# Pre-norm two-layer graph network: tanh hops, then rank-decayed neighbour sum

A Trainium2 kernel in Tile, and a series of changes to it. Each change is traced through the code, then its result is given.

`sweep1` streams the adjacency matrix in block pairs through ring buffers and `code` tiles not yet filled: TensorE aggregates the features for the first hop, while VectorE and ScalarE turn non-zero entries into one-byte neighbour counts in the `code` tiles. `finish_row` and `finish_last` complete hop one for each chunk of 1024 nodes, and `settle` later corrects the codes with the `after` totals. `sweep2` reloads only the blocks that hop two still needs; `finish_x2` runs in sections through `chain` and produces high and low feature halves in `feats`. `convert` expands codes to power-of-two weights in buffers taken from `spaces`, and `layer1` multiplies 128 units of weights with those features. A model clock kept in Python picks the emission order under `tc.manual_schedule()`, and Tile supplies semaphores and slots, many of which are reused by tag.

## The reference

~~~python
import numpy as np
import jax
import jax.numpy as jnp
def _softmax(x, axis=-1):
    return jax.nn.softmax(x, axis=axis)
def _gelu(x):
    return jax.nn.gelu(x, approximate=True)
def _silu(x):
    return jax.nn.silu(x)
def _sigmoid(x):
    return jax.nn.sigmoid(x)
def _layernorm(x, axis=-1, eps=1e-5):
    m = jnp.mean(x, axis=axis, keepdims=True)
    v = jnp.var(x, axis=axis, keepdims=True)
    return (x - m) / jnp.sqrt(v + eps)
def _scatter_add(tgt, idx, src, axis=0):
    return tgt.at[idx].add(src)
def _segment_sum(src, seg, n):
    return jax.ops.segment_sum(src, seg, n)
kernel_name = 'mk_adj_preln_d2_adj_64_726b22'
def setup_inputs(seed: int = 0):
    np.random.seed(seed)
    _w = jnp.asarray
    def _rec_inputs():
        import jax
        import jax.numpy as jnp
        _gk = jax.random.key(seed)
        x = -0.000929 + 1 * jax.random.normal(jax.random.fold_in(_gk, 1), (4096, 64), jnp.float32)
        _a = jax.random.bernoulli(jax.random.fold_in(_gk, 2), 0.0078125, (4096, 4096))
        _a = jnp.logical_or(_a, jnp.eye(4096, dtype=bool))
        _af = _a.astype(jnp.float32)
        _af = _af * jax.random.uniform(jax.random.fold_in(_gk, 3), (4096, 4096), jnp.float32, 0.05, 1)
        adj = _af
        return x, adj
    x, adj = _rec_inputs()
    def _L0_gnn_setup():
        import jax, jax.numpy as jnp
        import numpy as np
        HOP = 2
        N = 16384
        HIDDEN = 64
        key = jax.random.key(seed)
        k1, k2, k3 = jax.random.split(key, 3)
        user_embs = jax.random.normal(k1, (N, HIDDEN), dtype=jnp.float32)
        adj = jax.random.uniform(k2, (N, N), dtype=jnp.float32)
        limit = float(np.sqrt(6.0 / (2 * HIDDEN + HIDDEN)))
        W = jax.random.uniform(k3, (HOP, 2 * HIDDEN, HIDDEN), dtype=jnp.float32, minval=-limit, maxval=limit)
        return {'user_embs': user_embs, 'adj': adj, 'W': W}
    _L0_gnn_all = _L0_gnn_setup()
    _L0_gnn_in = {k: v for k, v in _L0_gnn_all.items() if k in ('W', )}
    del _L0_gnn_all
    def _L1_gnn_setup():
        import jax, jax.numpy as jnp
        import numpy as np
        N, D_IN, D_OUT = (8192, 64, 64)
        MAX_NEIGH = 100
        DECAY = 0.5
        key = jax.random.key(seed)
        k1, k2, k3, k4 = jax.random.split(key, 4)
        stdv = 1.0 / np.sqrt(D_OUT)
        inputs = {'input': jax.random.normal(k1, (N, D_IN), dtype=jnp.float32), 'adj': jax.random.randint(k2, (N, N), 0, 2).astype(jnp.float32), 'weight': jax.random.uniform(k3, (D_IN, D_OUT), minval=-stdv, maxval=stdv, dtype=jnp.float32), 'bias': jax.random.uniform(k4, (D_OUT,), minval=-stdv, maxval=stdv, dtype=jnp.float32)}
        return inputs
    _L1_gnn_all = _L1_gnn_setup()
    _L1_gnn_in = {k: v for k, v in _L1_gnn_all.items() if k in ('weight', 'bias', )}
    del _L1_gnn_all
    return {
        "x": x,
        "adj": adj,
        "L0_gnn_W": _L0_gnn_in["W"],
        "L1_gnn_weight": _L1_gnn_in["weight"],
        "L1_gnn_bias": _L1_gnn_in["bias"],
    }
def reference(x, adj, L0_gnn_W, L1_gnn_weight, L1_gnn_bias):
    import jax
    import jax.numpy as jnp
    def _L0_gnn_ref(user_embs, adj, W):
        import jax, jax.numpy as jnp
        import numpy as np
        HOP = 2
        N = 16384
        HIDDEN = 64
        x = user_embs
        for k in range(HOP):
            agg = adj @ x
            x = jnp.tanh(jnp.concatenate([agg, x], axis=1) @ W[k])
        return x
    def _L1_gnn_ref(input, adj, weight, bias):
        import jax, jax.numpy as jnp
        import numpy as np
        N, D_IN, D_OUT = (8192, 64, 64)
        MAX_NEIGH = 100
        DECAY = 0.5
        support = input @ weight
        mask = (adj != 0).astype(support.dtype)
        rank = jnp.cumsum(mask, axis=1)
        deg = rank[:, -1:]
        k = jnp.minimum(deg, float(MAX_NEIGH))
        pos = rank - (deg - k)
        w = mask * jnp.where(pos > 0, DECAY ** (k - pos), 0.0)
        out = w @ support + bias
        return out
    h = jnp.maximum(_layernorm(x, axis=-1), 0.0)
    x = x + _L0_gnn_ref(h, adj, L0_gnn_W)
    h = jnp.maximum(_layernorm(x, axis=-1), 0.0)
    x = x + _L1_gnn_ref(h, adj, L1_gnn_weight, L1_gnn_bias)
    return x
~~~

## The kernel

This version passes the check below.

~~~python
from contextlib import ExitStack
from functools import partial
import concourse.bass as bass
import concourse.tile as tile
from concourse import mybir
from concourse._compat import with_exitstack
F32 = mybir.dt.float32
BF16 = mybir.dt.bfloat16
F32R = mybir.dt.float32r
U32 = mybir.dt.uint32
U16 = mybir.dt.uint16
U8 = mybir.dt.uint8
I8 = mybir.dt.int8
AF = mybir.ActivationFunctionType
ALU = mybir.AluOpType
AX = mybir.AxisListType
P = 128
K = 100
LOW = 138
SCALE = float(2 ** (LOW - K))
LN2 = 0.6931471805599453
EPS = 1e-5
FLAG = 128
FULL = 127
ZERO = FLAG + FULL - 1 - K
ONE = float(2**23)
@with_exitstack
def gnn_kernel(
    ctx: ExitStack,
    tc: tile.TileContext,
    x: bass.AP,
    adjA: bass.AP,
    weights: bass.AP,
    out: bass.AP,
):
    nc = tc.nc
    D = x.shape[-1]
    N = out.shape[0]
    HOPS = 2
    NB = N // P
    CB = 8
    NCH = NB // CB
    CW = CB * P
    C = 512
    NC = CW // C
    TC = C // P
    RING = 6
    MARGIN = 9
    HB = NB // 2
    assert K + HB <= FULL
    ctx.enter_context(tc.manual_schedule())
    cpool = ctx.enter_context(tc.tile_pool(name="cpool", bufs=1))
    tpool = ctx.enter_context(tc.tile_pool(name="tpool", bufs=5))
    spool = ctx.enter_context(tc.tile_pool(name="spool", bufs=2))
    pacc = ctx.enter_context(tc.tile_pool(name="pacc", bufs=2, space=bass.MemoryType.PSUM))
    plow = ctx.enter_context(tc.tile_pool(name="plow", bufs=2, space=bass.MemoryType.PSUM))
    pone = ctx.enter_context(tc.tile_pool(name="pone", bufs=1, space=bass.MemoryType.PSUM))
    def place(shape, dtype, tag, name):
        return cpool.tile(shape, dtype, tag=tag, name=name)
    code = [[place([P, CB, CW], U8, f"code{g}{J}", "codes") for J in range(NCH)] for g in range(NCH)]
    hxs = [place([P, CB, 2 * D], F32, f"hx{q}", "hx") for q in range(NCH)]
    at = lambda b: hxs[b // CB][:, b % CB, :]
    code_at = lambda g, b: code[g][b // CB][:, b % CB, :]
    pre1 = cpool.tile([P, NB, D], F32, name="pre1")
    ring = [place([P, 2, CW], F32, f"ring{k}", "ring") for k in range(RING // 2)]
    mbuf = place([P, 2, 2, CW], U8, "mbuf", "mbuf")
    after = [place([P, N], U8, f"after{h}", "after") for h in range(2)]
    cnt = place([P, 2, 2, C], U16, "cnt", "cnt")
    places = [[v, 10**6, -1] for v in ring]
    for J in range(NCH):
        for j in range(NB // CB):
            v = code[J][j].rearrange("p b i -> p (b i)").bitcast(F32)
            v = v.rearrange("p (s i) -> p s i", i=CW)
            places.append([v, J * NB // 2 + (NB - CB * (j + 1)) // 2, -1])
    cnts = [[cnt[:, i, h] for h in range(2)] for i in range(2)]
    ov = out.rearrange("(p b) d -> p b d", b=NB)
    chunk = lambda q: slice(q * CB, (q + 1) * CB)
    flat = lambda ap: ap.rearrange("p b d -> p (b d)")
    def tmp(shape=None, dtype=F32, name="tmp"):
        return tpool.tile(shape or [P, C], dtype, tag="tmp", name=name)
    def one(name="one"):
        return pone.tile([P, C], F32, tag="one", name=name)
    def sums_of(name):
        return (
            pacc.tile([P, NC, C], F32, tag="acc", name=name),
            plow.tile([P, C], F32, tag="low", name=name + "_low"),
        )
    def two(name="two"):
        return pone.tile([P, C], F32, tag="two", name=name)
    def load_x(q):
        nc.sync.dma_start(pre1[:, chunk(q), :], x[q])
    wb = cpool.tile([P, HOPS * 2 + 2, D], F32, name="wb")
    wa = wb[:, HOPS * 2, :]
    bias_b = wb[:, HOPS * 2 + 1, :]
    wz = cpool.tile([P, 2, HOPS, 2, D], F32, name="wz")
    w0 = wb[:, 0, :]
    def load_weights():
        nc.sync.dma_start(wb, weights)
        for h in range(2):
            rows = slice(h * D, (h + 1) * D)
            nc.gpsimd.tensor_copy(
                wz[rows, h], wb[rows, : HOPS * 2].rearrange("p (k a) e -> p k a e", a=2)
            )
        nc.gpsimd.tensor_copy(both_w[:, 1, :].rearrange("p (h e) -> p h e", h=2), wz[:, :, 1, 1, :])
    warm = spool.tile([P, 1], F32, tag="warm", name="warm")
    nc.vector.memset(warm, 0.0)
    nc.scalar.activation(warm, warm, AF.Square)
    nc.vector.memset(wz, 0.0)
    diff = tmp([P, P], name="diff")
    nc.gpsimd.iota(
        diff, pattern=[[1, P]], base=0, channel_multiplier=-1,
        allow_small_or_imprecise_dtypes=True,
    )
    both_w = cpool.tile([P, 2, P], F32, name="both_w")
    ident = both_w[:, 0, :]
    nc.vector.tensor_scalar(ident, diff, 0.0, None, op0=ALU.is_equal)
    tri = cpool.tile([P, P], BF16, name="tri")
    nc.vector.tensor_scalar(tri, diff, 0.0, -1.0, op0=ALU.is_lt, op1=ALU.mult)
    off = cpool.tile([P, 1], F32, name="off")
    nc.vector.tensor_scalar(off, diff[:, P - 1 : P], float(2 * FULL), None, op0=ALU.mult)
    zero = cpool.tile([P, 1], F32, name="zero")
    nc.vector.memset(zero, -(ZERO + LOW) * LN2 - 5e-5)
    half = cpool.tile([P, CB], F32, name="half")
    nc.vector.memset(half, -0.5)
    def ln_relu(dst, src, scale=1.0):
        nb = src.shape[1]
        wide = lambda ap: ap[:, :, None].to_broadcast([P, nb, D])
        s1 = spool.tile([P, CB], F32, tag="s1", name="s1")[:, :nb]
        s2 = spool.tile([P, CB], F32, tag="s2", name="s2")[:, :nb]
        xc = tmp([P, CB, D], name="xc")[:, :nb]
        sq = tmp([P, CB, D], name="sq")[:, :nb]
        nc.vector.tensor_reduce(s1, src, axis=AX.X, op=ALU.add)
        nc.vector.scalar_tensor_tensor(xc, wide(s1), -1.0 / D, src, op0=ALU.mult, op1=ALU.add)
        nc.scalar.activation(sq, xc, AF.Square)
        yield
        nc.vector.tensor_reduce(s2, sq, axis=AX.X, op=ALU.add)
        nc.vector.tensor_scalar(s2, s2, scale**-2 / D, scale**-2 * EPS, op0=ALU.mult, op1=ALU.add)
        nc.gpsimd.tensor_tensor(s2, s2, half[:, :nb], op=ALU.pow)
        yield
        dst = xc if dst is None else dst
        nc.vector.scalar_tensor_tensor(dst, xc, 0.0, wide(s2), op0=ALU.max, op1=ALU.mult)
        return dst
    by_t = lambda ap: ap.rearrange("q (u p v) -> q u v p", u=2, v=2)
    def paired(po, terms):
        for n, (w, v) in enumerate(terms):
            for c in range(NC):
                nc.tensor.matmul(
                    po[c * D : (c + 1) * D, :], w(c), v(c),
                    start=n == 0, stop=n == len(terms) - 1,
                )
    def x1_of(po, I, terms):
        paired(po, terms + [(lambda c: wz[:, c, 0, 1], lambda c: flat(pre1[:, chunk(I), :]))])
        x1T = tmp(name="x1T")
        nc.scalar.activation(x1T, po, AF.Tanh)
        return x1T
    as_nodes = lambda ap: ap.rearrange("p (c t) e -> p t c e", c=NC)
    def mark_on_act(I, b, a):
        for r in range(2):
            m = code_at(I, b - r)
            sign = m.bitcast(I8)
            nc.scalar.activation(sign, a[:, r], AF.Sign)
            nc.scalar.activation(m, sign, AF.Square, scale=float((FLAG - 1 + 0.25) ** 0.5))
    def count_pair(I, b, a, marked):
        cnt = cnts[I % 2][b // HB]
        marks = [code_at(I, b - r) for r in range(2)]
        if not marked:
            m = mbuf[:, b // 2 % 2]
            nc.vector.tensor_scalar(
                m, a, 0.0, float(FLAG - 1), op0=ALU.not_equal, op1=ALU.mult
            )
            marks = [m[:, r] for r in range(2)]
        for r in range(2):
            q = code_at(I, b - r).bitcast(U16)
            if (b - r) % HB == HB - 1:
                nc.vector.tensor_scalar(
                    q, marks[r].bitcast(U16), float(FULL * 257), None, op0=ALU.add
                )
            else:
                nc.vector.tensor_tensor(q, marks[r].bitcast(U16), cnt, op=ALU.add)
            nc.vector.tensor_scalar(cnt, q, 0x7F7F, None, op0=ALU.bitwise_and)
    fused = lambda I, b: b < CB * I
    def agg_pair(acc, src, a, first, last):
        for c in range(NC):
            nc.tensor.matmul(
                acc[c * D : (c + 1) * D, :], src, a[:, c * C : (c + 1) * C],
                start=first, stop=last,
            )
    steps = []
    def step():
        while steps:
            try:
                next(steps[0])
                return
            except StopIteration:
                steps.pop(0)
    def features_T(I):
        pt = (two if I % 2 else one)(name="ph")
        for t in range(TC):
            for c in range(NC):
                nc.tensor.matmul(
                    pt[c * D : (c + 1) * D, t * P : (t + 1) * P],
                    hxs[I][:, c * TC + t, :D], ident, start=True, stop=True, skip_group_check=True,
                )
        nc.scalar.copy(
            by_t(flat(pre1[:, chunk(I), :])), pt.rearrange("q (u v p) -> q u v p", u=2, v=2)
        )
    def totals(I, both, tot):
        nc.vector.tensor_tensor(both.bitcast(U16), cnts[I % 2][0], cnts[I % 2][1], op=ALU.add)
        nc.scalar.copy(tot, both)
    def set_after(I, tot, banks):
        cols = slice(I * CW, (I + 1) * CW)
        for c, pb in enumerate(banks):
            nc.tensor.matmul(pb, tri, tot[:, c * C : (c + 1) * C], start=True, stop=True)
        for c, pb in enumerate(banks):
            nc.vector.tensor_scalar(
                after[1][:, cols][:, c * C : (c + 1) * C], pb, off, float(K), op0=ALU.add, op1=ALU.min
            )
        early = after[0][:, cols]
        nc.vector.tensor_scalar(
            early.bitcast(U16), cnts[I % 2][1], -1.0, float(FULL * 257), op0=ALU.mult, op1=ALU.add
        )
        nc.vector.tensor_tensor(
            early.bitcast(U16), early.bitcast(U16), after[1][:, cols].bitcast(U16), op=ALU.add
        )
        nc.vector.tensor_scalar(early, early, float(K), None, op0=ALU.min)
    def x1_and_share(I, x1T, Fx):
        banks = [one(name="pt"), two(name="pt")]
        v = by_t(x1T)
        for h, pt in enumerate(banks):
            pt = pt.rearrange("p (t w q) -> p t w q", t=2, w=2)
            if Fx is not None:
                f = by_t(Fx)
                for t in range(2):
                    nc.tensor.matmul(
                        pt[:, t, 1, :].rearrange("p (c e) -> p c e", c=NC), f[:, h, t, :], wz[:, :, 1, 0, :],
                        start=t == 0, stop=False, skip_group_check=True,
                    )
            for t in range(2):
                nc.tensor.matmul(
                    pt[:, t, :, :], v[:, h, t, :], both_w,
                    start=Fx is None and t == 0, stop=True, skip_group_check=True,
                )
        return banks
    def halves_of(banks, w):
        for h, pt in enumerate(banks):
            yield h, pt.rearrange("p (t w c e) -> p t w c e", t=2, w=2, c=NC)[:, :, w]
    def take(dst, banks, w):
        for h, pt in halves_of(banks, w):
            nc.scalar.copy(as_nodes(dst)[:, 2 * h : 2 * h + 2], pt)
    def finish_row(I, acc, held):
        if I:
            T = [tmp(name="T") for _ in range(NC)]
            for c in range(NC):
                nc.scalar.copy(T[c][:D], acc[0][:D, c, :])
                nc.scalar.copy(T[c][D:], acc[1][c * D : (c + 1) * D])
            Fx = tmp(name="Fx")
            for c in range(NC):
                nc.scalar.copy(Fx[c * D : (c + 1) * D], acc[0][D:, c, :])
            terms = [(lambda c: w0, lambda c: T[c])]
        else:
            S = tmp(name="S")
            nc.scalar.copy(S, acc[1])
            Fx = None
            terms = [(lambda c: wz[:, c, 0, 0], lambda c: S)]
        tot = tmp([P, CW], BF16, name="tot")
        totals(I, tmp([P, CW], U8, name="both"), tot)
        yield
        x1T = x1_of(one(name="po"), I, terms)
        yield
        banks = x1_and_share(I, x1T, Fx)
        take(hxs[I][:, :, D:], banks, 0)
        if I == 0:
            yield
            own = [v for k in sorted(held) for v in held[k]]
            for n, (b, a) in enumerate(own):
                agg_pair(acc[0][:, 0, :], at(b)[:, D:], a, n == 0, n == len(own) - 1)
            held.clear()
            G = tmp(name="G")
            nc.scalar.copy(G, acc[0][:, 0, :])
            yield
            g = by_t(G)
            for h, pt in halves_of(banks, 1):
                for t in range(2):
                    nc.tensor.matmul(
                        pt[:, t], g[:, h, t, :], wz[:, :, 1, 0, :],
                        start=False, stop=True, skip_group_check=True,
                    )
        take(pre1[:, chunk(I), :], banks, 1)
        yield
        set_after(I, tot, [one(name="pb"), two(name="pb")])
        all_settle(I)
    settled = []
    rows = []
    def all_settle(I):
        rows.append(I)
        settled.extend((J, I, s) for J in range(NCH) for s in (0, 4))
        settled.sort(key=lambda v: (-v[0], v[1], v[2]))
    def settle(at=0):
        J, g, s = settled.pop(at)
        q = code[g][J][:, s : s + 4, :].bitcast(U16)
        a = after[CB * J // HB][:, g * CW : (g + 1) * CW].bitcast(U16)
        nc.vector.tensor_tensor(
            q, q, a[:, None, :].to_broadcast([P, 4, CW // 2]), op=ALU.subtract
        )
        h = CB * J // HB
        if len(rows) == NCH and not any(CB * v[0] // HB == h for v in settled):
            space(place([P, CW], F32R, f"after{h}", "weights"), clock["DVE"] + 1.3)
    def sweep1():
        b0 = NB - 2
        load_x(NCH - 1)
        first = ln_relu(hxs[-1][:, CB - 2 :, :D], pre1[:, b0:, :])
        pairs = [(I, b) for I in range(NCH) for b in range(NB - 1, 0, -2)]
        tiles = []
        held = {}
        def load(upto, done):
            while len(tiles) < min(upto, len(pairs)):
                k = len(tiles)
                I, b = pairs[k]
                free = [v for v in places if k + MARGIN <= v[1] and v[2] < done and v[2] not in held]
                if not free:
                    assert k > done
                    return
                place = min(free, key=lambda v: v[2])
                place[2] = k
                a = place[0]
                n = NB - 1 - b
                if k == 0:
                    for r in range(2):
                        nc.sync.dma_start(a[:, r, :], adjA[I, n + r])
                else:
                    nc.sync.dma_start(a, adjA[I, n : n + 2].rearrange("r p i -> p r i"))
                tiles.append(a)
        marked = set()
        for k, (I, b) in enumerate(pairs):
            n = k % (NB // 2)
            if n == 0:
                acc = sums_of("acc")
            if k == 0:
                load(1, 0)
                load_x(2)
                load(2, 0)
                load_x(1)
                load(3, 0)
                load_x(0)
            if k == 9:
                load_weights()
            load(k + 5, k)
            if k == 0:
                next(first)
                next(first)
                rest = ln_relu(hxs[-1][:, : CB - 2, :D], pre1[:, NB - CB : b0, :])
                next(rest)
                for _ in first:
                    pass
                next(rest)
                more = ln_relu(hxs[2][:, :, :D], pre1[:, chunk(2), :])
                for _ in rest:
                    pass
                next(more)
                steps.append(more)
            if k in (2, 5):
                q = 1 - k // 3
                steps.append(ln_relu(hxs[q][:, :, :D], pre1[:, chunk(q), :]))
            a = tiles[k]
            count_pair(I, b, a, k in marked)
            for r in range(2):
                g = b - r
                if fused(I, g):
                    for c in range(NC):
                        nc.tensor.matmul(
                            acc[0][:, c, :], at(g), a[:, r, c * C : (c + 1) * C],
                            start=g == CB * I - 1, stop=g == 0,
                        )
                else:
                    agg_pair(acc[1], at(g)[:, :D], a[:, r], g == NB - 1, g == CB * I)
                if I == 0 and g < CB:
                    held.setdefault(k, []).append((g, a[:, r]))
            step()
            if k in (4, 6, 9, 13):
                features_T({4: 3, 6: 2, 9: 1, 13: 0}[k])
            j = k + (2 if k < NB // 2 - 2 else 3)
            if j < len(tiles):
                m = j % (NB // 2)
                if m % 2 == 1 and m >= 3 if j < NB // 2 else m % 3 == 2 and m > 3:
                    mark_on_act(*pairs[j], tiles[j])
                    marked.add(j)
            if I > 1 and n % 5 == 4:
                settle()
            if n == NB // 2 - 1 and I < NCH - 1:
                steps.append(finish_row(I, acc, held))
                step()
        while steps:
            step()
        return acc
    clock = {"PE": 0.0, "DVE": 0.0, "ACT": 0.0, "POOL": 0.0, "DMA": 0.0}
    def use(engine, us, after=0.0):
        clock[engine] = max(clock[engine], after) + us
        return clock[engine]
    def finish_last(acc):
        I = NCH - 1
        bytes_ = mbuf.rearrange("p a r i -> p (a r i)")
        tot = bytes_[:, 2 * CW :].bitcast(BF16)
        totals(I, bytes_[:, :CW], tot)
        S = tmp(name="S")
        nc.scalar.copy(S, acc[1])
        F = [tmp(name="F") for _ in range(NC)]
        for c in range(NC):
            nc.scalar.copy(F[c], acc[0][:, c, :])
        Fx = tmp(name="Fx")
        for c in range(NC):
            nc.scalar.copy(Fx[c * D : (c + 1) * D], acc[0][D:, c, :])
        use("ACT", 2.8, 0.2)
        yield
        po = one(name="po")
        x1T = x1_of(
            po, I, [(lambda c: wz[:, c, 0, 0], lambda c: S), (lambda c: wz[:, 0, 0, 0], lambda c: F[c])]
        )
        use("ACT", 0.65, use("PE", 2.3) + 0.2)
        yield
        banks = x1_and_share(I, x1T, Fx)
        take(hxs[I][:, :, D:], banks, 0)
        take(pre1[:, chunk(I), :], banks, 1)
        use("ACT", 1.5, use("PE", 2.8) + 0.2)
        yield
        set_after(I, tot, [one(name="pb"), two(name="pb")])
        feats[2] = place([P, CB, 2 * D], F32R, "cnt", "feat")
        use("DVE", 2.9, use("PE", 0.5) + 0.2)
        all_settle(I)
        space(feats[2].rearrange("p b d -> p (b d)"), clock["DVE"], 2)
    def finish_x2(I, acc):
        h = chunk(I)
        S = tmp(name="S")
        nc.scalar.copy(S, acc)
        xres = tmp([P, CB, D], name="xres")
        nc.sync.dma_start(xres, x[I])
        yield use("ACT", 0.6, clock["PE"] + 0.2) + 0.1
        pt = one(name="py")
        v = by_t(S)
        for t in range(TC):
            nc.tensor.matmul(
                pt[:, t * P : (t + 1) * P].rearrange("p (c e) -> p c e", c=NC),
                v[:, t // 2, t % 2, :], wz[:, :, 1, 0, :],
                start=True, stop=True, skip_group_check=True,
            )
        y = tmp([P, CB, D], name="y")
        nc.vector.tensor_tensor(
            as_nodes(y), pt.rearrange("p (t c e) -> p t c e", t=TC, c=NC), as_nodes(pre1[:, h, :]),
            op=ALU.add,
        )
        nc.scalar.activation(y, y, AF.Tanh)
        t = use("DVE", 0.7, use("PE", 1.15) + 0.2)
        yield use("ACT", 0.65, t + 0.1) - 0.5
        nc.vector.tensor_add(pre1[:, h, :], xres, y)
        t = use("DVE", 0.7, clock["ACT"] + 0.1)
        ln = ln_relu(None, pre1[:, h, :])
        next(ln)
        t = use("DVE", 1.4, t)
        yield use("ACT", 0.65, t + 0.1)
        next(ln)
        t = use("DVE", 0.9, clock["ACT"])
        yield use("POOL", 1.8, t + 0.1)
        try:
            next(ln)
        except StopIteration as stop:
            h2 = stop.value
        t = use("DVE", 0.9, clock["POOL"])
        if I == NCH - 1:
            feats[I] = feats[1] = place([P, CB, 2 * D], F32R, "mbuf", "feat")
        elif I == 0:
            feats[I] = feats[2]
        assert I > 1 or state["done"] >= CB * NCH * (2 - I)
        assert I != 2 or not any(w is lent[2] for w, _ in made[state["done"] :])
        hi, lo = feats[I][:, :, :D], feats[I][:, :, D:]
        nc.vector.tensor_scalar(hi, h2, SCALE, None, op0=ALU.mult)
        nc.vector.scalar_tensor_tensor(
            lo, h2, SCALE, hi.bitcast(F32), op0=ALU.mult, op1=ALU.subtract
        )
        ready[I] = use("DVE", 1.2, t + 0.1) + 0.2
        nc.gpsimd.tensor_tensor(
            pre1[:, h, :], pre1[:, h, :],
            bias_b[:, None, :].to_broadcast([P, CB, D]), op=ALU.add,
        )
    spaces = []
    lent = {}
    gone = []
    feats = {}
    def space(ap, t=0.0, until=None):
        if until is not None:
            lent[until] = ap
        if not any(ap is v for v in gone):
            spaces.append((ap, t))
    def give_back(J):
        gone.append(lent[J])
        spaces[:] = [v for v in spaces if v[0] is not lent[J]]
    def pair_space(tag, *ts):
        v = place([P, 2, CW], F32R, tag, "weights")
        for r in range(2):
            space(v[:, r, :], ts[r % len(ts)])
    parts = {}
    def part(g):
        return [parts[g // 2][:, g % 2, c, :] for c in range(NC)]
    order = {3: (0, 1, 2, 3), 2: (3, 0, 1, 2), 1: (2, 3, 0, 1), 0: (0, 1, 2, 3)}
    kept = {(3, 3), (2, 2), (1, 0), (1, 1)}
    units = [(J, g, n) for J in range(NCH - 1, -1, -1) for g in order[J] for n in range(CB)]
    sums = {}
    parted = set()
    ready = {}
    made = []
    done = {}
    chain = []
    state = {"done": 0, "lead": 5.0, "want": 4}
    def convert(engine=None):
        i = len(made)
        J, g, n = units[i]
        spaces.sort(key=lambda v: v[1])
        w, t = spaces.pop(0)
        v = (J, g, n // 4 * 4)
        if v in settled:
            settle(settled.index(v))
            done[J, g] = use("DVE", 1.25)
        t = max(t, done.get((J, g), 0.0) + 0.1)
        q = code[g][J][:, n, :]
        if engine == "DVE" or not engine and max(clock["ACT"], t) + 1.05 > max(clock["DVE"], t) + 1.4:
            nc.vector.tensor_scalar(
                state["bits"], q, float(ZERO), ONE, op0=ALU.subtract, op1=ALU.mult
            )
            nc.vector.tensor_scalar(
                w, state["bits"].bitcast(F32), 2.0 ** (127 - LOW), None, op0=ALU.mult
            )
            t = use("DVE", 1.4, t)
        else:
            nc.scalar.activation(w, q, AF.Exp, scale=LN2, bias=zero)
            t = use("ACT", 1.05, t)
        made.append([w, t + 0.1])
    def decode():
        while True:
            ahead = len(made) - state["done"]
            now = clock["PE"] + (0.5 if chain and ahead >= 8 else state["lead"])
            free = len(made) < len(units) and spaces and min(v[1] for v in spaces) <= now
            if free and clock["ACT"] <= now:
                convert("ACT")
            elif free and clock["DVE"] <= clock["PE"] + 1.0 and ahead < state["want"]:
                convert("DVE")
            elif settled and clock["DVE"] <= clock["PE"] + 1.5 and (
                not chain or max(clock["DVE"], clock["PE"]) <= max(chain[0][0], clock["PE"]) + 0.3
            ):
                J, g, s = settled[0]
                settle()
                done[J, g] = use("DVE", 1.25)
            else:
                return
    def layer1(n):
        for i in range(state["done"], min(state["done"] + n, len(units))):
            state["done"] += 1
            while len(made) <= i:
                convert()
            J, g, k = units[i]
            if k == 0 and g not in sums:
                sums[g] = pacc.tile([P, NC, C], F32, tag="acc", name="accl")
            first, last = k == 0 and (J + 1, g) not in kept, k == CB - 1 and (J, g) not in kept
            w = made[i][0]
            for c in range(NC):
                nc.tensor.matmul(
                    sums[g][:, c, :], feats[J][:, k, :], w[:, c * C : (c + 1) * C],
                    start=first, stop=last,
                )
            space(w, use("PE", 0.45, max(made[i][1], ready[J])) + 0.2)
            if k < CB - 1:
                continue
            t = clock["PE"] + 0.2
            if 0 < J < NCH - 1 or J and g % 2:
                pair_space(f"code{g}{J}", t)
            elif J:
                parts[g // 2] = place([P, 2, NC, C], F32, f"code{g}{J}", "parts")
            if (J, g) in kept:
                continue
            t = evict(J, g, sums.pop(g))
            if J == 0:
                outs.append((t + 0.1, partial(finish_out, g, part(g))))
    def evict(J, g, acc):
        t = clock["PE"] + 0.2
        new = g not in parted
        parted.add(g)
        for c, p in enumerate(part(g)):
            if not new:
                nc.vector.tensor_tensor(p, acc[:, c, :], p, op=ALU.add)
                t = use("DVE", 0.7, t)
            elif clock["ACT"] <= clock["DVE"]:
                nc.scalar.copy(p, acc[:, c, :])
                t = use("ACT", 0.65, t)
            else:
                nc.vector.tensor_copy(p, acc[:, c, :])
                t = use("DVE", 0.7, t)
        return t
    outs = []
    def finish_out(g, ys):
        last = g == order[0][-1]
        o = tmp(name="o")
        dst = ov[:, chunk(g), :]
        for hs in [range(NC)] if not last else [[0], [1]]:
            pt = (one if (g + hs[0]) % 2 else two)(name="pto")
            for h in hs:
                v = by_t(ys[h])
                for t in range(TC):
                    b = TC * h + t
                    nc.tensor.matmul(
                        pt[:, b * D : (b + 1) * D], v[:, t // 2, t % 2, :], wa,
                        start=b % (TC * len(hs)) == 0, stop=True, skip_group_check=True,
                    )
            s = slice(hs[0] * TC * D, (hs[-1] + 1) * TC * D)
            nc.vector.tensor_add(o[:, s], pt[:, s], flat(pre1[:, chunk(g), :])[:, s])
            b = slice(hs[0] * TC, (hs[-1] + 1) * TC)
            nc.sync.dma_start(dst[:, b, :], o[:, s].rearrange("p (t e) -> p t e", e=D))
        use("DVE", 0.7, use("PE", 2.2) + 0.2)
    def sweep2(acc):
        rings = sorted(range(RING // 2), key=lambda k: places[k][2])
        ring_all = [(k, r) for k in rings for r in range(2)]
        accs = {}
        state["bits"] = place([P, CW], U32, "hx0", "bits")
        plan = [(2, 16, 20), (3, 24, 32), (2, 20, 32), (1, 16, 32), (1, 8, 16), (0, 8, 32)]
        blocks = [(I, b) for I, b0, b1 in plan for b in range(b0, b1)]
        firsts = dict((v[0], v) for v in reversed(blocks))
        lasts = dict((v[0], v) for v in blocks)
        free = {s: 3.5 * (n // 2 - 2) for n, s in enumerate(ring_all)}
        slots = ring_all
        last = finish_last(acc)
        next(last)
        clock["DMA"] = -7.0
        total = len(blocks)
        n_late = 7 * CB
        def run_chain(now):
            if chain and chain[0][0] <= now:
                t, gen = chain.pop(0)
                t = next(gen, None)
                if t is not None:
                    chain.insert(0, (t, gen))
                return True
            return False
        def due(done_blocks):
            return (len(units) - n_late) * (done_blocks - 20) / (total - 20)
        def fill(s):
            while True:
                i = state["done"]
                if (
                    i + 2 > len(units) - n_late or units[i][0] not in ready or len(made) < i + 2
                    or max(ready[units[i][0]], made[i + 1][1]) > clock["PE"] + 0.3
                    or max(clock["DMA"], free[s]) + 1.33 + 2.2 < clock["PE"] + 0.9
                ):
                    return
                layer1(2)
                run_chain(clock["PE"])
                decode()
        seq = 0
        for n in range(0, total, 2):
            I, b = blocks[n]
            if n == 12:
                slots = ring_all[:4]
                pair_space(f"ring{rings[2]}", *(free[s] for s in ring_all[4:]))
            if I not in accs:
                accs[I] = two(name="acc1") if I == 1 else plow.tile([P, C], F32, tag="low", name="acc1")
            fill(slots[seq % len(slots)])
            for r in range(2):
                s = slots[seq % len(slots)]
                seq += 1
                a = ring[s[0]][:, s[1], :]
                nc.sync.dma_start(a, adjA[I, NB - 1 - b - r])
                landed = use("DMA", 1.33, free[s]) + 2.2
                agg_pair(accs[I], at(b + r)[:, D:], a, (I, b + r) == firsts[I], (I, b + r) == lasts[I])
                free[s] = use("PE", 0.9, landed)
            next(last, None)
            if (I, b) == (2, NB - 2):
                give_back(I)
            if (I, b + 1) == lasts[I]:
                gen = finish_x2(I, accs[I])
                chain.append((next(gen), gen))
            run_chain(clock["PE"])
            if I == 0:
                state["lead"] = 5.0 if chain else 3.0 if n >= total - 6 else 10.0
                state["want"] = 16
            decode()
            while state["done"] + 2 <= due(n + 2):
                J = units[state["done"]][0]
                if J not in ready or ready[J] > clock["PE"] + 1.0:
                    break
                layer1(2)
                run_chain(clock["PE"])
                decode()
        for k in rings[:2]:
            pair_space(f"ring{k}", free[k, 0], free[k, 1])
        state["lead"] = 2.5
        while state["done"] < len(units) or chain or outs:
            if 0 in ready:
                state["lead"] = 8.0
            if run_chain(clock["PE"]):
                decode()
                continue
            if len(outs) > 1 or outs and state["done"] == len(units):
                t, make = outs.pop(0)
                use("PE", 0.0, t)
                make()
                continue
            i = state["done"]
            if i < len(units) and units[i][0] in ready and ready[units[i][0]] <= clock["PE"] + 1.0:
                layer1(2)
                decode()
                continue
            decode()
            later = [x[0] for x in chain[:1]] + [t for t in ready.values()]
            clock["PE"] = min(t for t in later if t > clock["PE"])
    sweep2(sweep1())
def kernel(x, adj, L0_gnn_W, L1_gnn_weight, L1_gnn_bias):
    import numpy as np
    import concourse.bacc as bacc
    from concourse.bass_utils import run_bass_kernel_spmd
    adjA = np.asarray(adj).reshape(128, 4, 2, 2, 2, 128, 32).transpose(1, 6, 5, 2, 3, 0, 4)[:, ::-1]
    W = np.asarray(L0_gnn_W).reshape(4, 64, 64).transpose(1, 0, 2)
    bias = np.broadcast_to(np.asarray(L1_gnn_bias), (64, 1, 64))
    rows = np.concatenate([W, np.asarray(L1_gnn_weight)[:, None], bias], axis=1)
    arrays = {
        "x": np.ascontiguousarray(np.asarray(x).reshape(128, 4, 8, 64).transpose(1, 0, 2, 3)),
        "adjA": np.ascontiguousarray(adjA).reshape(4, 32, 128, 1024),
        "weights": np.ascontiguousarray(np.tile(rows, (2, 1, 1))),
    }
    nc = bacc.Bacc("TRN2", target_bir_lowering=False, num_devices=1)
    args = [
        nc.dram_tensor(f"in_{n}_dram", a.shape, F32, kind="ExternalInput").ap()
        for n, a in arrays.items()
    ]
    args.append(nc.dram_tensor("out_dram", np.shape(x), F32, kind="ExternalOutput").ap())
    with tile.TileContext(nc) as tc:
        gnn_kernel(tc, *args)
    r = run_bass_kernel_spmd(nc, [{f"in_{n}_dram": a for n, a in arrays.items()}], core_ids=[0])
    return r.results[0]["out_dram"]
~~~

## The check

Each version is built for the chip and then run in the instruction-level simulator with its race detector on. The run must end, and the outputs must be finite and agree with the reference within bounds. A version can fail by a data race (a PSUM bank conflict among them), a semaphore race, a deadlock, NaN or inf, wrong values, a read of memory that it has not written, or a refusal by the build. The simulator fills memory that was never written with NaN and refuses most reads of bytes that still belong to an earlier tile. Tile gives a tile its slot at its first write; tiles of one tag take their slots in the order in which the code first writes them, while other ready work may be reordered; a deadlock over slots is found when the kernel is built.

## Change 1, to the kernel above

~~~diff
--- before.py
+++ after.py
@@ -687,10 +687,7 @@
                 decode()
         for k in rings[:2]:
             pair_space(f"ring{k}", free[k, 0], free[k, 1])
-        state["lead"] = 2.5
         while state["done"] < len(units) or chain or outs:
-            if 0 in ready:
-                state["lead"] = 8.0
             if run_chain(clock["PE"]):
                 decode()
                 continue
~~~

The change removes both assignments to `state["lead"]` around the final loop of `sweep2`, so the value from the last adjacency block stays in force. Two things are to be checked: whether `state["done"]` has reached 64 when `finish_x2(0)` rewrites the buffer of `feats[2]`, and whether `convert` always finds an entry in `spaces` whose earlier readers are already issued.

`due(n + 2)` is (128 − 56)·(n − 18)/52, which is 69.2 at n = 68. The loop there runs `layer1(2)` while `state["done"] + 2` stays within it and breaks only on a missing or later `ready[J]`. Units below 64 have J = 3 or 2. `finish_x2(2)` is queued at n = 22 with four sections left, and `run_chain` is called in each of the 23 pairs from n = 24 to 68. So `done` is at least 64 before `finish_x2(0)` is created at n = 70, and the removed lines stand after that loop.

`chain` holds `finish_x2(0)` at n = 70, so `lead` keeps 5.0. It enters only `now` in `decode`, which tests `spaces` before converting. The other caller, `while len(made) <= i:`, runs when every made unit has been multiplied, and each gave its buffer back by `space(w, ...)` after its matmuls; only `lent[2]`, once it is in `gone`, is left out. Code, ring and `after` buffers also enter `spaces` only after the old tile's last reader is issued. Every wait therefore points back in code order.

Verdict: it passes the check.

Result: the version passed the check.

## Change 2, to the kernel above

This one passes the check and is taken as given; a later change starts from it.

~~~diff
--- before.py
+++ after.py
@@ -62,9 +62,9 @@
     at = lambda b: hxs[b // CB][:, b % CB, :]
     code_at = lambda g, b: code[g][b // CB][:, b % CB, :]
     pre1 = cpool.tile([P, NB, D], F32, name="pre1")
+    after = cpool.tile([P, 2, N], U8, name="after")
     ring = [place([P, 2, CW], F32, f"ring{k}", "ring") for k in range(RING // 2)]
     mbuf = place([P, 2, 2, CW], U8, "mbuf", "mbuf")
-    after = [place([P, N], U8, f"after{h}", "after") for h in range(2)]
     cnt = place([P, 2, 2, C], U16, "cnt", "cnt")
     places = [[v, 10**6, -1] for v in ring]
     for J in range(NCH):
@@ -213,14 +213,14 @@
             nc.tensor.matmul(pb, tri, tot[:, c * C : (c + 1) * C], start=True, stop=True)
         for c, pb in enumerate(banks):
             nc.vector.tensor_scalar(
-                after[1][:, cols][:, c * C : (c + 1) * C], pb, off, float(K), op0=ALU.add, op1=ALU.min
+                after[:, 1, cols][:, c * C : (c + 1) * C], pb, off, float(K), op0=ALU.add, op1=ALU.min
             )
-        early = after[0][:, cols]
+        early = after[:, 0, cols]
         nc.vector.tensor_scalar(
             early.bitcast(U16), cnts[I % 2][1], -1.0, float(FULL * 257), op0=ALU.mult, op1=ALU.add
         )
         nc.vector.tensor_tensor(
-            early.bitcast(U16), early.bitcast(U16), after[1][:, cols].bitcast(U16), op=ALU.add
+            early.bitcast(U16), early.bitcast(U16), after[:, 1, cols].bitcast(U16), op=ALU.add
         )
         nc.vector.tensor_scalar(early, early, float(K), None, op0=ALU.min)
     def x1_and_share(I, x1T, Fx):
@@ -290,21 +290,16 @@
         set_after(I, tot, [one(name="pb"), two(name="pb")])
         all_settle(I)
     settled = []
-    rows = []
     def all_settle(I):
-        rows.append(I)
         settled.extend((J, I, s) for J in range(NCH) for s in (0, 4))
         settled.sort(key=lambda v: (-v[0], v[1], v[2]))
     def settle(at=0):
         J, g, s = settled.pop(at)
         q = code[g][J][:, s : s + 4, :].bitcast(U16)
-        a = after[CB * J // HB][:, g * CW : (g + 1) * CW].bitcast(U16)
+        a = after[:, CB * J // HB, g * CW : (g + 1) * CW].bitcast(U16)
         nc.vector.tensor_tensor(
             q, q, a[:, None, :].to_broadcast([P, 4, CW // 2]), op=ALU.subtract
         )
-        h = CB * J // HB
-        if len(rows) == NCH and not any(CB * v[0] // HB == h for v in settled):
-            space(place([P, CW], F32R, f"after{h}", "weights"), clock["DVE"] + 1.3)
     def sweep1():
         b0 = NB - 2
         load_x(NCH - 1)
@@ -508,8 +503,8 @@
     made = []
     done = {}
     chain = []
-    state = {"done": 0, "lead": 5.0, "want": 4}
-    def convert(engine=None):
+    state = {"bias": 0.0, "done": 0, "lead": 5.0}
+    def convert():
         i = len(made)
         J, g, n = units[i]
         spaces.sort(key=lambda v: v[1])
@@ -520,7 +515,7 @@
             done[J, g] = use("DVE", 1.25)
         t = max(t, done.get((J, g), 0.0) + 0.1)
         q = code[g][J][:, n, :]
-        if engine == "DVE" or not engine and max(clock["ACT"], t) + 1.05 > max(clock["DVE"], t) + 1.4:
+        if max(clock["ACT"], t) + 1.05 > max(clock["DVE"], t) + 1.4 + state["bias"]:
             nc.vector.tensor_scalar(
                 state["bits"], q, float(ZERO), ONE, op0=ALU.subtract, op1=ALU.mult
             )
@@ -536,11 +531,10 @@
         while True:
             ahead = len(made) - state["done"]
             now = clock["PE"] + (0.5 if chain and ahead >= 8 else state["lead"])
-            free = len(made) < len(units) and spaces and min(v[1] for v in spaces) <= now
-            if free and clock["ACT"] <= now:
-                convert("ACT")
-            elif free and clock["DVE"] <= clock["PE"] + 1.0 and ahead < state["want"]:
-                convert("DVE")
+            if len(made) < len(units) and spaces and min(clock["DVE"], clock["ACT"]) <= now and (
+                min(v[1] for v in spaces) <= now
+            ):
+                convert()
             elif settled and clock["DVE"] <= clock["PE"] + 1.5 and (
                 not chain or max(clock["DVE"], clock["PE"]) <= max(chain[0][0], clock["PE"]) + 0.3
             ):
@@ -675,14 +669,14 @@
                 chain.append((next(gen), gen))
             run_chain(clock["PE"])
             if I == 0:
-                state["lead"] = 5.0 if chain else 3.0 if n >= total - 6 else 10.0
-                state["want"] = 16
+                state["lead"] = 10.0
             decode()
-            while state["done"] + 2 <= due(n + 2):
-                J = units[state["done"]][0]
-                if J not in ready or ready[J] > clock["PE"] + 1.0:
+            while state["done"] < min(due(n + 2) + 6, len(units) - n_late):
+                i = state["done"]
+                J = units[i][0]
+                if J not in ready or max(ready[J], made[i][1] if len(made) > i else 1e9) > clock["PE"] + 0.3:
                     break
-                layer1(2)
+                layer1(1)
                 run_chain(clock["PE"])
                 decode()
         for k in rings[:2]:
~~~

## Change 3, on top of change 2

~~~diff
--- before.py
+++ after.py
@@ -647,7 +647,7 @@
         seq = 0
         for n in range(0, total, 2):
             I, b = blocks[n]
-            if n == 12:
+            if n == 20:
                 slots = ring_all[:4]
                 pair_space(f"ring{rings[2]}", *(free[s] for s in ring_all[4:]))
             if I not in accs:
@@ -669,14 +669,13 @@
                 chain.append((next(gen), gen))
             run_chain(clock["PE"])
             if I == 0:
-                state["lead"] = 10.0
+                state["lead"] = 5.0 if chain else 3.0 if n >= total - 6 else 10.0
             decode()
-            while state["done"] < min(due(n + 2) + 6, len(units) - n_late):
-                i = state["done"]
-                J = units[i][0]
-                if J not in ready or max(ready[J], made[i][1] if len(made) > i else 1e9) > clock["PE"] + 0.3:
+            while state["done"] + 2 <= due(n + 2):
+                J = units[state["done"]][0]
+                if J not in ready or ready[J] > clock["PE"] + 1.0:
                     break
-                layer1(1)
+                layer1(2)
                 run_chain(clock["PE"])
                 decode()
         for k in rings[:2]:
~~~

The change keeps the third ring buffer for adjacency loads until `n == 20`, and restores the earlier `lead` values and two-unit `layer1` pacing. Two things are to be checked: whether the units due before the third ring is released can be converted with the spaces then available, and whether `lent[2]` is out of the pending part of `made` when `finish_x2(2)` writes `feats[2]`.

`due(n + 2)` is 72·(n − 18)/52: zero at n = 18 and 2.8 at n = 20. `fill` returns while 3 is missing from `ready`, which `finish_x2(3)` sets in the `run_chain` of n = 20. Until then one buffer circulates, `feats[2]`, which holds unit 0, and no unit is due. At n = 20 `pair_space` stands before `fill` and adds two buffers, whose slots last served `seq` 16 and 17 at n = 16. `decode` makes units 1 and 2 in them, and `layer1(2)` issues units 0 and 1.

Unit 0's buffer returns to `spaces` there, before `give_back(2)` at n = 22, so it can be taken once more. `done` is 2, and three buffers allow only units 2, 3 and 4 to be pending. `due(24)` = 5.5 issues 2 and 3 at n = 22; `due(26)` = 8.3 covers 4 and 5 at n = 24. Before 4 and 5, `finish_x2(2)` can run three sections: on creation, after units 2 and 3, and in the main `run_chain` of n = 24. Its fifth section, which writes `feats[2]`, meets no pending `lent[2]`.

Verdict: it passes the check.

Result: the version passed the check.

## Change 4, to the kernel above

~~~diff
--- before.py
+++ after.py
@@ -302,9 +302,8 @@
         nc.vector.tensor_tensor(
             q, q, a[:, None, :].to_broadcast([P, 4, CW // 2]), op=ALU.subtract
         )
-        h = CB * J // HB
-        if len(rows) == NCH and not any(CB * v[0] // HB == h for v in settled):
-            space(place([P, CW], F32R, f"after{h}", "weights"), clock["DVE"] + 1.3)
+        if len(settled) in (0, 2 * NCH * HB // CB) and "bits" in state:
+            space(place([P, CW], F32R, f"after{len(settled) and 1}", "weights"), clock["DVE"] + 1.3)
     def sweep1():
         b0 = NB - 2
         load_x(NCH - 1)
~~~

The change makes `settle` release an `after` buffer for weights when `len(settled)` is 0 or 16 and `bits` exists, instead of testing `rows` and the remaining entries. Two things are to be checked: whether `len(settled)` can equal 16 in `sweep2` only after `all_settle(3)` has run, and whether at that count no `settled` entry still needs `after[1]`.

`state["bits"]` is placed on entry to `sweep2`, but `all_settle(3)` stands in the fourth section of `finish_last`, reached at n = 4. Rows 0 to 2 entered 24 entries, and `sweep1` settled six (I = 2 and 3, n = 4, 9, 14), which leaves 18. In the `decode` of n = 0 `spaces` is empty, DVE's clock is 0 and PE's 4.1, so it settles twice. The second call leaves 16, with three rows known.

Four of those 16 have J = 2 and read `after[1]`, which `set_after(3)` has still to write. Yet a new tile of tag `after1` enters `spaces`, and the next turn of `decode` calls `convert("ACT")`: `AF.Exp` writes it. `cpool` has one slot per tag, held by the old `after[1]` until its last access.

The Trainium skill's PSUM page calls ScalarE's queue strict FIFO. Behind that `Exp` stand the `take` copies of n = 2, which read the `pt` tiles in `one` and `two`, one slot each. `set_after(3)` needs those slots for `pb`, from which it writes the old `after[1]`. The `Exp` waits for that write, and the circle is closed.

Verdict: it deadlocks.

Result: the version deadlocked.

~~~text
DeadlockException: Deadlock detected!
Tile weights_1097 (needed by I-1098, InstActivation from kernel.py::531) is waiting for a slot of tag 'after1' of pool 'cpool' (bufs=1); all of that tag's slots are held by after_101.
If the tiles on a line above must be live at the same time, raise bufs= for their tag or give some of them another tag.
  line 729, in kernel: with tile.TileContext(nc) as tc:
~~~

## Change 5, on top of change 3

~~~diff
--- before.py
+++ after.py
@@ -680,10 +680,7 @@
                 decode()
         for k in rings[:2]:
             pair_space(f"ring{k}", free[k, 0], free[k, 1])
-        state["lead"] = 2.5
         while state["done"] < len(units) or chain or outs:
-            if 0 in ready:
-                state["lead"] = 8.0
             if run_chain(clock["PE"]):
                 decode()
                 continue
@@ -694,7 +691,7 @@
                 continue
             i = state["done"]
             if i < len(units) and units[i][0] in ready and ready[units[i][0]] <= clock["PE"] + 1.0:
-                layer1(2)
+                layer1(1)
                 decode()
                 continue
             decode()
~~~

The change drops the two `state["lead"]` assignments around the final loop of `sweep2` and issues one `layer1` unit per turn there instead of two. Two things are to be checked: whether `state["done"]` has reached 64 when the chain of `finish_x2(0)` rewrites the buffer of `feats[2]`, and whether `later` always holds a time beyond `clock["PE"]` when the loop takes its minimum.

`due(n + 2)` is 72·(n − 18)/52, which gives 69.2 at n = 68. The loop in the adjacency part still calls `layer1(2)`, converting by force where a unit is not made, and breaks only on `ready`. Units below 64 belong to J = 3 and 2. `finish_x2(2)` is queued at n = 22 with four sections left, and `run_chain` is called in all 23 pairs from n = 24 to 68. So `done` is at least 64 before `finish_x2(0)` is created at n = 70. The final loop only adds to it, one unit per turn.

The `min` over `later` is reached when `run_chain` is false, no out is taken and no unit is issued. If units remain and the next J is absent from `ready`, its `finish_x2` is still in `chain`, and `chain[0][0]` exceeds `clock["PE"]`, or it would have run. If J is present, `ready[J]` exceeds `clock["PE"] + 1.0`. Both times are in `later`. With 128 units done, `ready[0]` was set by the last section of the last generator, so `chain` is empty, and any remaining out is taken earlier. `lead` appears in none of these tests.

Verdict: it passes the check.

Result: the version passed the check.
